# A change to a kernel

A Trainium2 kernel in raw Bass. Each change is traced through the code before it is run; then its result is given, and at the end why.

## The inputs

The reference program's inputs, by name, type and shape:

~~~text
x: float32 [8, 256, 256]
ctx_2048: float32 [8, 1601, 256]
mask_BxS2_bk0: bool [8, 1601]
L0_xattn_wq: float32 [256, 2048]
L0_xattn_wk: float32 [256, 512]
L0_xattn_wv: float32 [256, 512]
L0_xattn_wo: float32 [2048, 256]
L0_xattn_wk_ctx: float32 [256, 512]
L0_xattn_wv_ctx: float32 [256, 512]
L0_xattn_q_norm_w: float32 [128]
L0_xattn_k_norm_w: float32 [128]
L0_ffn_gate: float32 [8, 256]
L0_ffn_expert_bias: float32 [8]
L0_ffn_w1: float32 [8, 128, 256]
L0_ffn_w2: float32 [8, 256, 128]
L0_ffn_w3: float32 [8, 128, 256]
L0_ffn_shared_w1: float32 [128, 256]
L0_ffn_shared_w2: float32 [256, 128]
L0_ffn_shared_w3: float32 [128, 256]
L1_ffn_router_w: float32 [256, 8]
L1_ffn_gate_w: float32 [8, 256, 512]
L1_ffn_up_w: float32 [8, 256, 512]
L1_ffn_down_w: float32 [8, 512, 256]
~~~

## The kernel

This version passes the check below. Parts that the changes do not touch are left out, as marked.

~~~python
from contextlib import ExitStack
import concourse.bass as bass
from concourse import mybir
F32 = mybir.dt.float32
F32R = mybir.dt.float32r
BF16 = mybir.dt.bfloat16
U32 = mybir.dt.uint32
U8 = mybir.dt.uint8
ALU = mybir.AluOpType
ACT = mybir.ActivationFunctionType
AX = mybir.AxisListType
P = 128
B, L, D = 8, 256, 256
T = 1601
NH, NKV, HD = 16, 4, 128
GRP = NH // NKV
DC = D // P
TOK = B * L
NT = TOK // P
QT = L // P
CT = -(-T // P)
# ... lines 22 to 29 left out
E1, H1 = 8, 512
HC1 = H1 // P
ESLOTS = NT + E1 - 1
def scope(ctx, nc):
    sems = []
    def sb(name, shape, dt=F32):
        return ctx.enter_context(nc.sbuf_tensor(name, shape, dt))
    def psum(name, shape, dt=F32):
        return ctx.enter_context(nc.psum_tensor(name, shape, dt))
    def sem(name):
        sems.append(ctx.enter_context(nc.semaphore(name)))
        return sems[-1]
# ... lines 42 to 47 left out
            def _(pool):
                first = 0
                for n in range(len(nums)):
                    if n + 1 == len(nums) or nums[n + 1] != nums[n] + 1:
                        pool.sem_clear(range(nums[first], nums[n] + 1))
                        first = n + 1
    ctx.push(clear)
    return sb, psum, sem
def positive(count):
    return not (isinstance(count, int) and count <= 0)
NORM_TILES = 4
NORM_PARTS = NT // NORM_TILES
# ... lines 60 to 63 left out
    stats, _, stats_ready, var_ready, _, _ = memory
    tiles = range(part * NORM_TILES, (part + 1) * NORM_TILES)
# ... lines 66 to 71 left out
    _, var_eps, _, var_ready, eps_added, rstd_ready = memory
    tiles = slice(part * NORM_TILES, (part + 1) * NORM_TILES)
# ... lines 74 to 77 left out
GRAN = 1 + NKV
W1 = (2 * NKV + NH) * HD
LN_EPS, RMS_EPS = 1e-5, 1e-6
def self_projections(nc, x_sb, x_loaded, ident_loaded, half_made, w_dram, rope_dram, qw_dram, kw_dram, q_dram, k_dram, v_dram,
                     mean_var, rstd, half, ident):
    wq_d, wk_d, wv_d = w_dram
    with ExitStack() as ctx:
        sb, psum, sem = scope(ctx, nc)
# ... lines 86 to 92 left out
        xn = sb("xn1", [P, 2, D])
# ... lines 94 to 108 left out
        ps_x = psum("ps_x1", [P, 512])
        tab_loaded = sem("tab_loaded")
        w_hi_done, w_lo_done = sem("w1_hi_done"), sem("w1_lo_done")
        table_ready = sem("table_ready")
        xn_ready, xt_ready = sem("xn1_ready"), sem("xt1_ready")
# ... lines 114 to 118 left out
        v_copied, store_begun = sem("v1_copied"), sem("store1_begun")
        out_written = [sem(f"out1_written{j}") for j in range(GRAN)]
        v_written = [sem(f"v1_written{j}") for j in range(2)]
        NB = NT // 2
        LAST = NB - 1
        WPIECES = W1 // 512
        w_loaded = [sem(f"w1_loaded{j}") for j in range(WPIECES)]
# ... lines 126 to 130 left out
        LEAD = 4
        LASTG = 2 * GRAN
        CH = 3
        def exists(f, last):
            return not (last and f >= LASTG)
# ... lines 136 to 225 left out
                def normalise(t, slot):
                    tile = bass.ds(t, 1)
                    nc.vector.tensor_scalar(xn[:, slot, :], x_sb[:, tile, :].rearrange("p a n -> p (a n)"),
                                            mean_var[:, tile, 0], rstd[:, tile], ALU.subtract, ALU.mult).then_inc(xn_ready, 1)
# ... lines 230 to 399 left out
def context_projections(nc, ctx_dram, wk_dram, wv_dram, kw_dram, wo_dram, q_dram, k_dram, v_dram, half, ident, operands):
# ... lines 401 to 403 left out
    LAST = NB - 1
    END_BODIES = 3
    FIRST_BODIES = -(-CT // TB)
    LEAD = 2
# ... lines 408 to 410 left out
    _, _, _, _, _, wo_hi, wo_lo = operands
    with ExitStack() as ctx:
        sb, psum, sem = scope(ctx, nc)
# ... lines 414 to 439 left out
        t_done, k_copied, v_copied, store_begun = sem("t2_done"), sem("k2_copied"), sem("v2_copied"), sem("store2_begun")
# ... lines 441 to 443 left out
        def exists(t, last):
            return not (last and t >= TB)
        with nc.Block() as block:
# ... lines 447 to 483 left out
                def load(i, p):
                    act.sem_inc(load_begun, 1)
                    act.dma_start(c_raw[:, p % 2, :, :], ctx_dram[bass.ds((i * 2 + p) * 2, 2)].rearrange("t p c n -> p t (c n)")).then_inc(c_loaded[p % 2], 16)
# ... lines 487 to 543 left out
            def _(dve):
# ... lines 545 to 557 left out
                def normalise(i, t):
                    dve.wait_ge(rms_done, i * TB + t + 1)
                    if positive(i * TB + t - TB + 1):
                        dve.wait_ge(t_done, i * TB + t - TB + 1)
                    nc.vector.tensor_tensor(normed[:, t % TB, :].rearrange("p (h d) -> p h d", h=NKV),
                                            ps_k[:, t % TB, :].rearrange("p (h d) -> p h d", h=NKV),
                                            rms[:, t % TB, :].unsqueeze(2).to_broadcast([P, NKV, HD]), ALU.mult).then_inc(normed_done, 1)
# ... lines 565 to 597 left out
            def _(pool):
                def root(i, t):
                    pool.wait_ge(sum_done, i * TB + t + 1)
                    pool.sem_inc(sum_taken, 1)
                    nc.gpsimd.tensor_scalar(sq_mean[:, t, :], sq_sum[:, t, :], 1.0 / HD, RMS_EPS, ALU.mult, ALU.add).then_inc(mean_done, 1)
                    pool.wait_ge(mean_done, i * TB + t + 1)
                    if positive(i * TB + t - TB + 1):
                        pool.wait_ge(normed_done, i * TB + t - TB + 1)
                    nc.gpsimd.tensor_tensor(rms[:, t, :], sq_mean[:, t, :], half[:, 0:NKV], ALU.pow).then_inc(rms_done, 1)
                for t in range(TB):
                    root(0, t)
                with pool.Fori(1, NB) as i:
                    for t in range(TB):
                        root(i, t)
# ... lines 612 to 658 left out
RING = 4
# ... lines 660 to 666 left out
    sb, _, sem = scope(ctx, nc)
# ... lines 668 to 670 left out
    raw_q, raw_k, _, kq_loaded, _, _, _ = operands
# ... lines 672 to 674 left out
    _, _, raw_v, _, v_loaded, _, _ = operands
    sp.dma_start(raw_v[:, :], v_dram[bass.ds(it, 1)].rearrange("a p k n -> p (a k n)")).then_inc(v_loaded, 16)
def attention(nc, q_dram, k_dram, v_dram, x_sb, ident, ident_bf, mask_bf, operands):
    raw_q, raw_k, raw_v, kq_loaded, v_loaded, wo_hi, wo_lo = operands
    with ExitStack() as ctx:
        sb, psum, sem = scope(ctx, nc)
# ... lines 681 to 715 left out
        LAST = BG // BODY_IT - 1
# ... lines 717 to 720 left out
        with nc.Block() as block:
            @block.sync
            def _(sp):
                with sp.Fori(1, BG) as it:
                    sp.wait_ge(kq_hi, it * KQ_PIECES)
                    sp.wait_ge(kq_lo, it * KQ_PIECES)
                    load_kq(sp, it, q_dram, k_dram, operands)
                    sp.wait_ge(vv_hi, it * V_PIECES)
                    sp.wait_ge(vv_lo, it * V_PIECES)
                    load_v(sp, it, v_dram, operands)
# ... lines 731 to 913 left out
            def _(pool):
                def normalise(i, n):
                    _, qt, _ = head(i, n)
                    pool.wait_ge(inv_ready, i * 16 + n + 1)
                    pool.sem_inc(norm_begun, 1)
                    for p in range(4):
                        lo, hi = score_cols(qt, p)
                        hi = min(hi, NKV_USED)
                        nc.gpsimd.tensor_scalar(prob[:, n % PB, lo:hi], prob[:, n % PB, lo:hi],
                                                inv_sum[:, n % PB:n % PB + 1], 1.0, ALU.mult, ALU.mult).then_inc(norm_done, 1)
# ... lines 924 to 959 left out
            def _(pe):
# ... lines 961 to 976 left out
                def transposes(i, u, c):
# ... lines 978 to 983 left out
                    for blk in blocks_of(qt, c):
                        keys = keys_of(blk)
                        for j in range(2):
                            at = (blk % 2) * 256 + j * P
# ... lines 988 to 1051 left out
                    body(i, i == LAST)
                project(LAST, BODY_U - 1)
GT = 4
# ... lines 1055 to 1061 stand in the diff
        norm = norm_memory(sb, sem, "norm2")
        w_raw = sb("w4_raw", [P, 3, E0, D])
        w_bf = sb("w4_bf", [P, 3, E0, D], BF16)
        sw = sb("w4_shared", [P, 3, D])
        gate = sb("gate4", [P, DC, E0])
        bias = sb("bias4", [P, E0])
        xn = sb("xn4", [P, NT, D])
        xt = sb("xt4", [P, DC, TOK])
        score = sb("score4", [P, NT, E0])
        biased = sb("biased4", [P, NT, E0])
        best = sb("best4", [P, NT, 8])
# ... lines 1073 to 1092 left out
        h3_f = sb("h3_4_f", [P, N])
        act_f = sb("act4_f", [P, N])
# ... lines 1095 to 1101 stand in the diff
        ps_b = psum("ps_b4", [P, 1024], BF16)
        ps_y = psum("ps_y4", [P, 2, 512])
        turned = [ps_h1[:, 0, :], ps_h1[:, 1, :], ps_h3[:, :], ps_y[:, 1, :]]
        w_loaded = [sem(f"w4_loaded{e}") for e in range(E0)]
        sw_loaded, gate_loaded = sem("sw4_loaded"), sem("gate4_loaded")
        w_cast = sem("w4_cast")
        xn_ready, xt_ready, xt_copied = sem("xn4s"), sem("xt4s"), sem("xt4_copied")
# ... lines 1109 to 1114 left out
        silu_ready, act_ready = sem("silu4s"), sem("act4s")
        expf_ready, denf_ready, invf_ready, siluf_ready = sem("exp4fs"), sem("den4fs"), sem("inv4fs"), sem("silu4fs")
# ... lines 1117 to 1123 stand in the diff
        with nc.Block() as block:
            @block.sync
            def _(sp):
                sp.dma_start(gate[:, :, :], gate_dram.rearrange("(c p) e -> p c e", p=P)).then_inc(gate_loaded, 16)
                sp.dma_start(bias[:, :], bias_dram.rearrange("(a e) -> a e", a=1).to_broadcast([P, E0])).then_inc(gate_loaded, 16)
                for n, w in enumerate((sw1_dram, sw3_dram)):
                    sp.dma_start(sw[:, n, :].rearrange("p (c h) -> p c h", c=DC), w.rearrange("(c p) h -> p c h", p=P)).then_inc(sw_loaded, 16)
                sp.dma_start(sw[:, 2, :], sw2_dram).then_inc(sw_loaded, 16)
                for e in range(E0):
                    for n, w in enumerate((w1_dram, w3_dram)):
# ... lines 1134 to 1147 stand in the diff
                        nc.gpsimd.tensor_copy(w_bf[:, n, e, :], w_raw[:, n, e, :]).then_inc(w_cast, 1)
                def scale(i, e):
                    if positive(i * E0 + e - 1):
                        pool.wait_ge(xbt_ready, i * E0 + e - 1)
                    pool.sem_inc(scale_begun, 1)
# ... lines 1153 to 1234 left out
            def _(dve):
                def choose():
# ... lines 1237 to 1251 left out
                    places = iota[:, 0:E0].unsqueeze(1).to_broadcast([P, NT, E0])
# ... lines 1253 to 1347 left out
            def _(pe):
                def turn(g):
# ... lines 1350 to 1352 left out
                    for t in range(2):
                        for c in range(DC):
                            at = (t * DC + c) * P
# ... lines 1356 to 1376 left out
                def hidden(i, s):
# ... lines 1378 to 1396 left out
                def add(t, a, b, first=False, last=False):
# ... lines 1398 to 1454 left out
                with pe.Fori(1, NG - 1) as i:
                    group(i, False)
# ... lines 1457 to 1463 stand in the diff
    KP = CT * P
    SL = 4
    RINGC = 4
    PIECES = [(0, 4), (4, 8), (8, 12), (12, CT)]
    with ExitStack() as ctx:
        sb, psum, sem = scope(ctx, nc)
# ... lines 1470 to 1479 left out
        xn = sb("xn5", [P, 2, D])
# ... lines 1481 to 1491 left out
        ps_s = psum("ps_s5", [P, SL, 512])
        ps_t = psum("ps_t5", [P, 2, 512])
        ps_o = psum("ps_o5", [P, 2, 512])
# ... lines 1495 to 1501 stand in the diff
        sum_ready, recip_ready, inv_ready = sem("sum5"), sem("recip5"), sem("inv5")
        pt_ready, hi_done, lo_done, pv_done, x_added = sem("pt5"), sem("pt5_his"), sem("pt5_los"), sem("pv5"), sem("x5_added")
        def exists(n, last):
            return not (last and n >= UB)
# ... lines 1506 to 1509 left out
        with nc.Block() as block:
# ... lines 1511 to 1588 left out
            def _(act):
# ... lines 1590 to 1611 left out
                def high(i, u, c):
# ... lines 1613 to 1617 left out
                    nc.scalar.activation(pt_hi[:, k % RINGC, 0:w], ps_t[:, k % 2, 0:w], ACT.Copy).then_inc(hi_done, 1)
                def high_x(i, v):
                    act.wait_ge(xt_ready, i * UB + v + 1)
# ... lines 1621 to 1626 stand in the diff
                    high_x(0, v)
                for x in range(4):
# ... lines 1629 to 1636 left out
                def body(i, last):
                    for u in range(UB):
                        for s in range(SL):
# ... lines 1640 to 1645 left out
                                split_t(i, u // 2 + 2, x)
                            if s % 2 == 1 and not (last and u >= 2):
# ... lines 1648 to 1657 stand in the diff
                    tile = bass.ds(i * UB + v, 1)
                    if positive(i * UB + v - 1):
                        dve.wait_ge(xt_ready, i * UB + v - 1)
                    nc.vector.tensor_scalar(xn[:, v % 2, :], x_sb[:, tile, :].rearrange("p a n -> p (a n)"),
                                            mean_var[:, tile, 0], rstd_scaled[:, tile], ALU.subtract, ALU.mult).then_inc(xn_ready, 1)
# ... lines 1663 to 1704 left out
                def scale_rstd(first, end):
                    dve.wait_ge(norm[-1], end)
                    tiles = slice(first * NORM_TILES, end * NORM_TILES)
# ... lines 1708 to 1763 left out
            def _(pe):
# ... lines 1765 to 1829 left out
                def body(i, last):
                    for u in range(UB):
                        for s in range(SL):
# ... lines 1833 to 1837 left out
                            if exists(u + 2, last):
                                scores(i, u + 2, s)
                body(0, False)
                with pe.Fori(1, LAST) as i:
# ... lines 1842 to 1849 stand in the diff
        router = sb("router6", [P, DC, E1])
        xn = sb("xn6", [P, NT, D])
        xt = sb("xt6", [P, 2, 2 * DC * P])
        score = sb("score6", [P, NT, E1])
        best = sb("best6", [P, NT, 8])
# ... lines 1855 to 1860 left out
        share_int = sb("share6_int", [P, E1])
        slots = sb("slots6", [P, E1])
        slots_upto = sb("slots_upto6", [P, E1, E1])
        end = sb("end6", [P, E1])
        first_slot = sb("first_slot6", [P, E1])
# ... lines 1866 to 1886 stand in the diff
                sp.dma_start(router[:, :, :], router_dram.rearrange("(c p) e -> p c e", p=P)).then_inc(router_loaded, 16)
                for dst, src in zip(weights, weights_dram):
                    sp.dma_start(dst[:, :, :, :], src.rearrange("e (c p) n -> p e c n", p=P)).then_inc(w_loaded, 16)
            @block.vector
            def _(dve):
# ... lines 1892 to 1895 left out
                for t in range(NT):
                    if t % NORM_TILES == 0:
                        part = t // NORM_TILES
                        if part + 1 < NORM_PARTS:
# ... lines 1900 to 1905 stand in the diff
                    nc.vector.max(best[:, t, :], score[:, t, :]).then_inc(maxed, 1)
                dve.wait_ge(maxed, NT)
# ... lines 1908 to 1914 stand in the diff
                nc.vector.tensor_tensor(onehot[:, :, :], iota[:, 0:E1].unsqueeze(1).to_broadcast([P, NT, E1]),
                                        best_f[:, :].unsqueeze(2).to_broadcast([P, NT, E1]), ALU.is_equal).then_inc(is_own, 1)
                dve.wait_ge(is_own, 1)
                nc.vector.tensor_copy(onehot_bf[:, :, :], onehot[:, :, :]).then_inc(is_own_bf, 1)
# ... lines 1919 to 1932 left out
                nc.vector.tensor_scalar(first_row[:, :], first_slot[:, :], float(P), None, ALU.mult).then_inc(first_rows, 1)
                dve.wait_ge(first_rows, 1)
                nc.vector.tensor_tensor(row[:, :, :], ps_n[:, 0:NT * E1].rearrange("p (t e) -> p t e", t=NT),
                                        first_row[:, :].unsqueeze(1).to_broadcast([P, NT, E1]), ALU.add).then_inc(rows, 1)
# ... lines 1937 to 1945 stand in the diff
                nc.vector.tensor_reduce(passed_n[:, :], passed[:, :, :], AX.X, ALU.add).then_inc(passed_s, 1)
                dve.wait_ge(passed_s, 1)
# ... lines 1948 to 1955 stand in the diff
                def turn(g):
                    pe.wait_ge(xn_ready, 2 * g + 2)
                    if g >= 2:
                        pe.wait_ge(xt_copied, g - 1)
# ... lines 1960 to 1973 left out
                pe.wait_ge(is_own_bf, 1)
                nc.tensor.matmul(ps_n[:, 0:NT * E1], upper_bf[:, :], onehot_bf[:, :, :].rearrange("p t e -> p (t e)"), start=True, stop=False, skip_group_check=True)
                for t in range(NT):
# ... lines 1977 to 1982 stand in the diff
                    act.wait_ge(xt_ready, g + 1)
                    if g >= 2:
                        act.wait_ge(logits, g - 1)
                    nc.scalar.activation(xt[:, g % 2, :], ps_t[:, g % 2, :], ACT.Copy).then_inc(xt_copied, 1)
                act.wait_ge(logits, NT // 2)
# ... lines 1988 to 2169 stand in the diff
        ident = sb("ident", [P, P])
        ident_bf = sb("ident_bf", [P, P], BF16)
        iota = sb("iota", [P, P])
        upper_bf = sb("upper_bf", [P, P], BF16)
        ones_bf = sb("ones_bf", [P, P], BF16)
        causal_bf = sb("causal_bf", [P, P], BF16)
        half = sb("half", [P, 64])
        mean_var = sb("mean_var", [P, NT, 2])
        rstd = sb("rstd", [P, NT])
        upper = sb("upper", [P, P])
        causal = sb("causal", [P, P])
        ident_loaded, x_loaded, consts_loaded, half_made, made = sem("ident_loaded"), sem("x_loaded"), sem("consts_loaded"), sem("half_made"), sem("consts_made")
        with nc.Block() as block:
            @block.sync
            def _(sp):
                sp.dma_start(ident[:, :], ident_dram).then_inc(ident_loaded, 16)
                sp.dma_start(x_sb[:, :, :], x_dram.rearrange("b (t p) d -> p (b t) d", p=P)).then_inc(x_loaded, 16)
                for dst, src in ((iota, iota_dram), (upper, upper_dram), (causal, causal_dram)):
                    sp.dma_start(dst[:, :], src).then_inc(consts_loaded, 16)
            @block.vector
            def _(dve):
                nc.vector.memset(half[:, :], -0.5).then_inc(half_made, 1)
        self_projections(nc, x_sb, x_loaded, ident_loaded, half_made, (wq, wk, wv), rope_dram, q_norm_w, k_norm_w, q_dram, k_dram, v_dram, mean_var, rstd, half, ident)
        with nc.Block() as block:
            @block.vector
            def _(dve):
                nc.vector.memset(ones_bf[:, :], 1.0).then_inc(made, 1)
                dve.wait_ge(consts_loaded, 48)
                dve.wait_ge(ident_loaded, 16)
                for dst, src in ((ident_bf, ident), (upper_bf, upper), (causal_bf, causal)):
                    nc.vector.tensor_copy(dst[:, :], src[:, :]).then_inc(made, 1)
                dve.wait_ge(made, 4)
        with ExitStack() as attention_ctx:
# ... lines 2203 to 2220 stand in the diff
    import numpy as np
    import concourse.bacc as bacc
    from concourse.bass_utils import run_bass_kernel_spmd
    context = np.zeros((B, TP, D), np.float32)
# ... lines 2225 to 2238 left out
        ("ident", np.eye(P, dtype=np.float32)), ("iota", np.tile(np.arange(P, dtype=np.float32), (P, 1))),
# ... lines 2240 to 2250 left out
~~~

## The check

Each version is built for the chip and then run in the instruction-level simulator with its race detector on. The run must end, and the outputs must be finite and agree with the reference within bounds. A version can fail by a data race, a semaphore race, a deadlock, NaN or inf, wrong values, a read of memory that it has not written, or a refusal by the build. The simulator fills memory that was never written with NaN and refuses most reads of bytes that still belong to an earlier tile. The race detector takes semaphore waits and drains, with what follows from them, as order. Queue order serves between TensorE's matmuls and transposes, except in the row-tile case below; on another engine it does not order a compute instruction's write after an earlier compute instruction's read, whatever the distance. It also counts as data races, when nothing orders them, two engines on one PSUM bank and 32-partition quadrant, reads included; two matmuls from different row tiles of one tiling mode into one bank and quadrant; and two Pool instructions in which different Q7 cores both read or both write the same 16 partitions, the cores being counted from each operand's start partition. A wait on an engine's compute instruction covers its earlier compute instructions. Most reads of SBUF or PSUM bytes last written under another tensor's name are refused, padding included.

## Change 1, to the kernel above

~~~diff
--- before.py
+++ after.py
@@ -1055,7 +1055,7 @@
 NG = NT // GT
 EXP_FLOOR = -44.0
 def moe_two_of_eight(nc, x_sb, gate_dram, bias_dram, w1_dram, w3_dram, w2_dram, sw1_dram, sw3_dram, sw2_dram,
-                     mean_var, rstd, half, ident, ident_bf, iota, sorted_dram):
+                     mean_var, rstd, half, ident, ident_bf, iota):
     with ExitStack() as ctx:
         sb, psum, sem = scope(ctx, nc)
         N = GT * P
@@ -1095,7 +1095,6 @@
         y_bf = sb("y4_bf", [P, 2, 2 * D], BF16)
         score_exp = sb("score_exp4", [P, NT, E0])
         score_den = sb("score_den4", [P, NT, E0])
-        zeros = sb("zeros4", [P, D])
         ps_acc = psum("ps_acc4", [P, 2, 512])
         ps_h1 = psum("ps_h1_4", [P, 2, 512])
         ps_h3 = psum("ps_h3_4", [P, 512])
@@ -1117,7 +1116,6 @@
         score_exps, score_dens = sem("score_exp4s"), sem("score_den4s")
         y_done, y_copied, y_last_copied, summed, x_added = sem("y4"), sem("y4_copied"), sem("y4_last_copied"), sem("summed4"), sem("x4_added")
         shared_done = sem("shared4")
-        zeros_ready, zeroed = sem("zeros4s"), sem("zeroed4")
         STEPS = E0 + 1
         LASTS = STEPS - 1
         PAIRS = NT // 2
@@ -1134,14 +1132,10 @@
                         sp.dma_start(w_raw[:, n, e, :].rearrange("p (c h) -> p c h", c=DC),
                                      w[e].rearrange("(c p) h -> p c h", p=P)).then_inc(w_loaded[e], 16)
                     sp.dma_start(w_raw[:, 2, e, :], w2_dram[e]).then_inc(w_loaded[e], 16)
-                sp.wait_ge(zeros_ready, 1)
-                sp.dma_start(sorted_dram.rearrange("(s p) d -> p s d", p=P), zeros[:, :].unsqueeze(1).to_broadcast([P, ESLOTS, D])).then_inc(zeroed, 16)
-                sp.wait_ge(zeroed, 16)
             @block.gpsimd
             def _(pool):
                 for part in range(NORM_PARTS):
                     norm_rstd(nc, pool, mean_var, rstd, half, norm, part)
-                nc.gpsimd.memset(zeros[:, :], 0.0).then_inc(zeros_ready, 1)
                 for e in range(E0):
                     pool.wait_ge(w_loaded[e], 16 * 3)
                     for n in range(3):
@@ -1457,7 +1451,7 @@
                 group(NG - 1, True)
                 sums(NG - 1, LASTS, 0)
                 sums(NG - 1, LASTS, 1)
-def memory_attention(nc, x_sb, ctx_t_dram, ctx_dram, mask_dram, mean_var, rstd, half, ident):
+def memory_attention(nc, x_sb, ctx_t_dram, ctx_dram, mask_dram, x_rows, rows_written, mean_var, rstd, half, ident):
     UB = 2 * QT
     NB = NT // UB
     LAST = NB - 1
@@ -1495,7 +1489,7 @@
         norm = norm_memory(sb, sem, "norm3")
         t_loaded, r_loaded, m_loaded = [sem(f"t5_loaded{x}") for x in range(4)], [sem(f"r5_loaded{x}") for x in range(4)], [sem(f"m5_loaded{j}") for j in range(2)]
         th_done, tl_done, rh_done, rl_done = sem("t5_hi"), sem("t5_lo"), sem("r5_hi"), sem("r5_lo")
-        mask_begun = sem("mask5_begun")
+        mask_begun, store_begun = sem("mask5_begun"), sem("store5_begun")
         zeroed, row0_ready, pen_ready, scaled = sem("zeroed5"), sem("row0_5s"), sem("pen5s"), sem("rstd5s")
         xn_ready, xt_ready, xt_hi_done, xt_lo_done = sem("xn5s"), sem("xt5s"), sem("xt5_his"), sem("xt5_los")
         scores_ready, max_ready, neg_max_ready, exp_done = sem("scores5"), sem("max5"), sem("neg_max5s"), sem("exp5")
@@ -1621,6 +1615,11 @@
                     if positive((i * UB + v - 1) * SL):
                         act.wait_ge(scores_ready, (i * UB + v - 1) * SL)
                     nc.scalar.activation(xt_hi[:, v % 2, :, :], ps_o[:, v % 2, D:2 * D].rearrange("p (c n) -> p c n", c=DC), ACT.Copy).then_inc(xt_hi_done, 1)
+                def store_rows(i, u):
+                    at = i * UB + u
+                    act.wait_ge(x_added, at + 1)
+                    act.sem_inc(store_begun, 1)
+                    act.dma_start(x_rows[bass.ds(at * P, P), :], x_sb[:, bass.ds(at, 1), :].rearrange("p a n -> p (a n)")).then_inc(rows_written, 16)
                 for x in range(4):
                     split_t(0, 0, x)
                 for v in range(2):
@@ -1648,10 +1647,16 @@
                                 split_r(i, u // 2 + 1, x)
                             if s == 2 and exists(u + 3, last):
                                 high_x(i, u + 3)
+                            if s == 3 and u >= 2:
+                                store_rows(i, u - 2)
+                            elif s == 3 and positive(i):
+                                store_rows(i - 1, u + 2)
                 body(0, False)
                 with act.Fori(1, LAST) as i:
                     body(i, False)
                 body(LAST, True)
+                for u in range(2, UB):
+                    store_rows(LAST, u)
             @block.vector
             def _(dve):
                 def normalise(i, v):
@@ -1842,8 +1847,9 @@
                     body(i, False)
                 body(LAST, True)
 TO_INT = 1.5 * 2.0 ** 23
-def route_to_slots(nc, x_sb, router_dram, weights_dram, weights, w_loaded, sorted_dram, mean_var, rstd, half, ident, upper_bf, ones_bf, iota,
-                   place, expert_of, max_prob):
+FACTS = 4
+def route_to_slots(nc, x_sb, router_dram, weights_dram, weights, w_loaded, mean_var, rstd, half, ident, upper_bf, ones_bf, iota,
+                   read_at, write_at, fact, expert_of):
     with ExitStack() as ctx:
         sb, psum, sem = scope(ctx, nc)
         norm = norm_memory(sb, sem, "norm4")
@@ -1866,21 +1872,35 @@
         first_row = sb("first_row6", [P, E1])
         row = sb("row6", [P, NT, E1])
         own_row = sb("own_row6", [P, NT, E1])
-        place_f = sb("place_f6", [P, NT])
+        place = sb("place6", [P, NT])
+        slot_part = sb("slot_part6", [P, NT])
+        slot_int = sb("slot_int6", [P, NT])
+        slot = sb("slot6", [P, NT])
+        lane = sb("lane6", [P, NT])
+        in_slot = sb("in_slot6", [P, NT, ESLOTS])
+        in_lane = sb("in_lane6", [P, NT, P])
+        token = sb("token6", [P, NT])
+        own = sb("own6", [P, NT, FACTS])
+        facts = sb("facts6", [P, NT, FACTS, ESLOTS])
+        holds = sb("holds6", [P, ESLOTS])
+        beyond = sb("beyond6", [P, ESLOTS])
         passed = sb("passed6", [P, ESLOTS, E1])
         passed_n = sb("passed_n6", [P, ESLOTS])
         passed_min = sb("passed_min6", [P, ESLOTS])
         ps_t = psum("ps_t6", [P, 2, 512])
         ps_l = psum("ps_l6", [P, NT * E1])
         ps_n = psum("ps_n6", [P, (NT + 1) * E1])
-        router_loaded, upto_ready = sem("router6_loaded"), sem("upto6s")
+        ps_f = psum("ps_f6", [P, FACTS * ESLOTS])
+        router_loaded, upto_ready, tokens_made = sem("router6_loaded"), sem("upto6s"), sem("tokens6_made")
         xn_ready, xt_ready, xt_copied, logits, scored = sem("xn6s"), sem("xt6s"), sem("xt6_copied"), sem("logits6"), sem("scored6")
         choice_begun, maxed, indexed, idx_f = sem("choice6_begun"), sem("best6s"), sem("best6_at"), sem("best6_f")
-        prob_copied, is_own, is_own_bf, counted = sem("prob6"), sem("onehot6s"), sem("onehot6_bfs"), sem("counted6")
+        own_set, is_own, is_own_bf, counted = sem("own6s"), sem("onehot6s"), sem("onehot6_bfs"), sem("counted6")
         shared, share_rounded, slots_ready, upto_slots, ends = sem("share6s"), sem("share6_ints"), sem("slots6s"), sem("slots_upto6s"), sem("end6s")
-        first_slots, first_rows, rows, own_rows, places = sem("first_slot6s"), sem("first_row6s"), sem("row6s"), sem("own_row6s"), sem("place_f6s")
-        place_ready, compared, passed_s, passed_max, table_ready = sem("place6"), sem("passed6s"), sem("passed_n6s"), sem("passed_min6s"), sem("expert_of6")
-        scattered = sem("scattered6")
+        first_slots, first_rows, rows, own_rows, places = sem("first_slot6s"), sem("first_row6s"), sem("row6s"), sem("own_row6s"), sem("place6s")
+        slot_parts, slot_rounded, slot_ready, lanes = sem("slot_part6s"), sem("slot_int6s"), sem("slot6s"), sem("lane6s")
+        in_slots, facts_ready, in_lanes, held = sem("in_slot6s"), sem("facts6s"), sem("in_lane6s"), sem("held6")
+        fact_ready, beyond_ready, holds_ready, at_ready = sem("fact6s"), sem("beyond6s"), sem("holds6s"), sem("at6s")
+        compared, passed_s, passed_max, table_ready = sem("passed6s"), sem("passed_n6s"), sem("passed_min6s"), sem("expert_of6")
         with nc.Block() as block:
             @block.sync
             def _(sp):
@@ -1900,6 +1920,9 @@
                             norm_mean_var(nc, dve, x_sb, mean_var, norm, part + 1)
                         dve.wait_ge(norm[-1], part + 1)
                     nc.vector.tensor_scalar(xn[:, t, :], x_sb[:, t, :], mean_var[:, t, 0:1], rstd[:, t:t + 1], ALU.subtract, ALU.mult).then_inc(xn_ready, 1)
+                dve.wait_ge(tokens_made, 1)
+                for n, src in enumerate((token[:, :], mean_var[:, :, 0], rstd[:, :])):
+                    nc.vector.tensor_copy(own[:, :, n], src).then_inc(own_set, 1)
                 dve.wait_ge(scored, 1)
                 dve.sem_inc(choice_begun, 1)
                 for t in range(NT):
@@ -1908,7 +1931,7 @@
                 dve.sem_inc(choice_begun, 1)
                 for t in range(NT):
                     nc.vector.max_index(best_at[:, t, :], best[:, t, :], score[:, t, :]).then_inc(indexed, 1)
-                nc.vector.tensor_copy(max_prob[:, :], best[:, :, 0]).then_inc(prob_copied, 1)
+                nc.vector.tensor_copy(own[:, :, 3], best[:, :, 0]).then_inc(own_set, 1)
                 dve.wait_ge(indexed, NT)
                 nc.vector.tensor_copy(best_f[:, :], best_at[:, :, 0]).then_inc(idx_f, 1)
                 dve.wait_ge(idx_f, 1)
@@ -1937,9 +1960,26 @@
                 dve.wait_ge(rows, 1)
                 nc.vector.tensor_tensor(own_row[:, :, :], row[:, :, :], onehot[:, :, :], ALU.mult).then_inc(own_rows, 1)
                 dve.wait_ge(own_rows, 1)
-                nc.vector.tensor_reduce(place_f[:, :], own_row[:, :, :], AX.X, ALU.add).then_inc(places, 1)
+                nc.vector.tensor_reduce(place[:, :], own_row[:, :, :], AX.X, ALU.add).then_inc(places, 1)
                 dve.wait_ge(places, 1)
-                nc.vector.tensor_copy(place[:, :], place_f[:, :]).then_inc(place_ready, 1)
+                nc.vector.tensor_scalar(slot_part[:, :], place[:, :], 1.0 / P, (P - 1) / (2 * P), ALU.mult, ALU.subtract).then_inc(slot_parts, 1)
+                dve.wait_ge(slot_parts, 1)
+                nc.vector.tensor_scalar(slot_int[:, :], slot_part[:, :], TO_INT, None, ALU.add).then_inc(slot_rounded, 1)
+                dve.wait_ge(slot_rounded, 1)
+                nc.vector.tensor_scalar(slot[:, :], slot_int[:, :], TO_INT, None, ALU.subtract).then_inc(slot_ready, 1)
+                dve.wait_ge(slot_ready, 1)
+                nc.vector.scalar_tensor_tensor(lane[:, :], slot[:, :], -float(P), place[:, :], ALU.mult, ALU.add).then_inc(lanes, 1)
+                nc.vector.tensor_tensor(in_slot[:, :, :], iota[:, 0:ESLOTS].unsqueeze(1).to_broadcast([P, NT, ESLOTS]),
+                                        slot[:, :].unsqueeze(2).to_broadcast([P, NT, ESLOTS]), ALU.is_equal).then_inc(in_slots, 1)
+                dve.wait_ge(in_slots, 1)
+                dve.wait_ge(own_set, FACTS)
+                nc.vector.tensor_tensor(facts[:, :, :, :], in_slot[:, :, :].unsqueeze(2).to_broadcast([P, NT, FACTS, ESLOTS]),
+                                        own[:, :, :].unsqueeze(3).to_broadcast([P, NT, FACTS, ESLOTS]), ALU.mult).then_inc(facts_ready, 1)
+                dve.wait_ge(lanes, 1)
+                for part in range(NORM_PARTS):
+                    tiles = slice(part * NORM_TILES, (part + 1) * NORM_TILES)
+                    nc.vector.tensor_tensor(in_lane[:, tiles, :], iota[:, :].unsqueeze(1).to_broadcast([P, NORM_TILES, P]),
+                                            lane[:, tiles].unsqueeze(2).to_broadcast([P, NORM_TILES, P]), ALU.is_equal).then_inc(in_lanes, 1)
                 nc.vector.tensor_tensor(passed[:, :, :], iota[:, 0:ESLOTS].unsqueeze(2).to_broadcast([P, ESLOTS, E1]),
                                         end[:, :].unsqueeze(1).to_broadcast([P, ESLOTS, E1]), ALU.is_ge).then_inc(compared, 1)
                 dve.wait_ge(compared, 1)
@@ -1948,8 +1988,17 @@
                 nc.vector.tensor_scalar(passed_min[:, :], passed_n[:, :], float(E1 - 1), None, ALU.min).then_inc(passed_max, 1)
                 dve.wait_ge(passed_max, 1)
                 nc.vector.tensor_copy(expert_of[:, :], passed_min[:, :]).then_inc(table_ready, 1)
+                dve.wait_ge(held, 1)
+                nc.vector.tensor_copy(fact[:, :, :], ps_f[:, :].rearrange("p (n s) -> p n s", n=FACTS)).then_inc(fact_ready, 1)
+                dve.wait_ge(fact_ready, 1)
+                nc.vector.tensor_scalar(read_at[:, :], fact[:, 0, :], 1.0, 0.0, ALU.subtract, ALU.max).then_inc(at_ready, 1)
+                nc.vector.tensor_scalar(beyond[:, :], fact[:, 0, :], 0.0, float(2 * TOK), ALU.is_equal, ALU.mult).then_inc(beyond_ready, 1)
+                dve.wait_ge(beyond_ready, 1)
+                nc.vector.tensor_tensor(holds[:, :], beyond[:, :], fact[:, 0, :], ALU.add).then_inc(holds_ready, 1)
+                dve.wait_ge(holds_ready, 1)
+                nc.vector.tensor_scalar(write_at[:, :], holds[:, :], 1.0, None, ALU.subtract).then_inc(at_ready, 1)
                 dve.wait_ge(table_ready, 1)
-                dve.wait_ge(prob_copied, 1)
+                dve.wait_ge(at_ready, 2)
             @block.tensor
             def _(pe):
                 pe.wait_ge(router_loaded, 16)
@@ -1977,6 +2026,12 @@
                     last = nc.tensor.matmul(ps_n[:, (t + 1) * E1:].rearrange("p (n e) -> p n e", e=E1), ones_bf[:, :],
                                             onehot_bf[:, t:t + 1, :].to_broadcast([P, NT - t, E1]), start=False, stop=t == NT - 1, skip_group_check=True)
                 last.then_inc(counted, 1)
+                pe.wait_ge(facts_ready, 1)
+                for t in range(NT):
+                    if t % NORM_TILES == 0:
+                        pe.wait_ge(in_lanes, t // NORM_TILES + 1)
+                    last = nc.tensor.matmul(ps_f[:, :], in_lane[:, t, :], facts[:, t, :, :].rearrange("p n s -> p (n s)"), start=t == 0, stop=t == NT - 1)
+                last.then_inc(held, 1)
             @block.scalar
             def _(act):
                 for g in range(NT // 2):
@@ -1988,182 +2043,161 @@
                 nc.scalar.activation(score[:, :, :], ps_l[:, :].rearrange("p (t e) -> p t e", t=NT), ACT.Sigmoid).then_inc(scored, 1)
             @block.gpsimd
             def _(pool):
+                nc.gpsimd.iota(token[:, :], [[P, NT]], base=1, channel_multiplier=1, allow_small_or_imprecise_dtypes=True).then_inc(tokens_made, 1)
                 for part in range(NORM_PARTS):
                     norm_rstd(nc, pool, mean_var, rstd, half, norm, part)
-                pool.wait_ge(xn_ready, NT)
-                pool.wait_ge(place_ready, 1)
-                for t in range(NT):
-                    nc.gpsimd.indirect_dma_start(sorted_dram, bass.IndirectOffsetOnAxis(ap=place[:, t:t + 1], axis=0), xn[:, t, :], None).then_inc(scattered, 16)
-                pool.wait_ge(scattered, 16 * NT)
-def moe_slots(nc, x_sb, weights, sorted_dram, y_dram, out_dram, ident, place, expert_of, max_prob, w_loaded):
+def moe_slots(nc, x_rows, rows_written, weights, out_rows, ident, read_at, write_at, fact, expert_of, w_loaded):
     gate_w, up_w, down_w = weights
+    RING = 4
+    LEAD = RING
     with ExitStack() as ctx:
         sb, psum, sem = scope(ctx, nc)
-        xs = sb("xs7", [P, 2, D])
+        xg = sb("xg7", [P, RING, D])
+        xn = sb("xn7", [P, 2, D])
         xt = sb("xt7", [P, 2, DC, P])
         sig = sb("sig7", [P, H1])
         silu = sb("silu7", [P, H1])
         hid = sb("hid7", [P, H1])
         ht = sb("ht7", [P, HC1, P])
-        y = sb("y7", [P, 2, D])
-        back = sb("back7", [P, NT, D])
+        made = sb("made7", [P, RING, D])
         ps_x = psum("ps_x7", [P, 512])
         ps_g = psum("ps_g7", [P, 512])
         ps_u = psum("ps_u7", [P, 512])
         ps_h = psum("ps_h7", [P, 512])
         ps_y = psum("ps_y7", [P, 2, 512])
-        xs_loaded = [sem(f"xs7_loaded{j}") for j in range(2)]
-        y_written = [sem(f"y7_written{j}") for j in range(2)]
-        io_begun = sem("io7_begun")
-        xt_ready, xt_copied, gate_done, up_done = sem("xt7s"), sem("xt7_copied"), sem("gate7"), sem("up7")
+        gathered = [sem(f"gathered7_{j}") for j in range(RING)]
+        written = [sem(f"written7_{j}") for j in range(RING)]
+        xn_ready, xt_ready, xt_copied, gate_done, up_done = sem("xn7s"), sem("xt7s"), sem("xt7_copied"), sem("gate7"), sem("up7")
         sig_ready, silu_ready, hid_ready, ht_ready, ht_copied = sem("sig7s"), sem("silu7s"), sem("hid7s"), sem("ht7s"), sem("ht7_copied")
-        y_done, y_copied = sem("y7s"), sem("y7_copied")
-        returned = [sem(f"returned7_{q}") for q in range(4)]
-        x_added, out_written = sem("x7_added"), sem("out_written")
-        Q = NT // 4
-        PAIRS = (ESLOTS - 3) // 2
-        def all_slots(engine, step):
-            for s in range(2):
-                step(s, s)
-            with engine.Fori(1, PAIRS) as i:
-                for j in range(2):
-                    step(i * 2 + j, j)
-            for s in range(2 * PAIRS, ESLOTS):
-                step(s, s % 2)
-        def exists(s):
-            return not isinstance(s, int) or s < ESLOTS
+        y_done, made_ready = sem("y7s"), sem("made7s")
         with nc.Block() as block:
-            @block.sync
-            def _(sp):
-                def load(s, j, n):
-                    if positive(n):
-                        sp.wait_ge(xt_ready, s - 1)
-                        sp.sem_inc(io_begun, 1)
-                    sp.dma_start(xs[:, j, :], sorted_dram[bass.ds(s * P, P), :]).then_inc(xs_loaded[j], 16)
-                def step(s, j):
-                    if exists(s + 3):
-                        load(s + 3, 1 - j, 1)
-                    sp.wait_ge(y_copied, s + 1)
-                    sp.sem_inc(io_begun, 1)
-                    sp.dma_start(y_dram[bass.ds(s * P, P), :], y[:, j, :]).then_inc(y_written[j], 16)
-                load(0, 0, 0)
-                load(1, 1, 0)
-                load(2, 0, 1)
-                all_slots(sp, step)
-                for q in range(4):
-                    sp.wait_ge(x_added, (q + 1) * Q)
-                    sp.dma_start(out_dram[:, q * Q:(q + 1) * Q, :], x_sb[:, q * Q:(q + 1) * Q, :]).then_inc(out_written, 16)
-                sp.wait_ge(out_written, 16 * 4)
+            @block.gpsimd
+            def _(pool):
+                def gather(s):
+                    nc.gpsimd.indirect_dma_start(xg[:, s % RING, :], None, x_rows,
+                                                 bass.IndirectOffsetOnAxis(ap=read_at[:, s:s + 1], axis=0)).then_inc(gathered[s % RING], 16)
+                pool.wait_ge(rows_written[0], rows_written[1])
+                for s in range(LEAD):
+                    gather(s)
+                for s in range(ESLOTS):
+                    pool.wait_ge(made_ready, s + 1)
+                    nc.gpsimd.indirect_dma_start(out_rows, bass.IndirectOffsetOnAxis(ap=write_at[:, s:s + 1], axis=0), made[:, s % RING, :], None,
+                                                 bounds_check=TOK - 1, oob_is_err=False).then_inc(written[s % RING], 16)
+                    if s + LEAD < ESLOTS:
+                        gather(s + LEAD)
+                for j in range(RING):
+                    pool.wait_ge(written[j], 16 * ((ESLOTS + RING - 1 - j) // RING))
             @block.tensor
             def _(pe):
-                def turn_x(s, j):
-                    pe.wait_ge(xs_loaded[j], 16 * (s // 2 + 1))
-                    if positive(s):
+                def turn_x(s):
+                    pe.wait_ge(xn_ready, s + 1)
+                    if s >= 1:
                         pe.wait_ge(xt_copied, s)
                     for c in range(DC):
-                        last = nc.tensor.transpose(ps_x[:, c * P:c * P + P], xs[:, j, c * P:c * P + P], ident[:, :])
+                        last = nc.tensor.transpose(ps_x[:, c * P:c * P + P], xn[:, s % 2, c * P:c * P + P], ident[:, :])
                     last.then_inc(xt_ready, 1)
                 def expert(s):
-                    return pe.value_load(expert_of[0:1, bass.ds(s, 1)], min_val=0, max_val=E1 - 1)
-                def hidden(s, j, e):
+                    return pe.value_load(expert_of[0:1, s:s + 1], min_val=0, max_val=E1 - 1)
+                def hidden(s, e):
                     pe.wait_ge(xt_copied, s + 1)
-                    if positive(s):
+                    if s >= 1:
                         pe.wait_ge(hid_ready, s)
                     for ps, w, done in ((ps_g, gate_w, gate_done), (ps_u, up_w, up_done)):
                         for c in range(DC):
-                            last = nc.tensor.matmul(ps[:, :], xt[:, j, c, :], w[:, bass.ds(e, 1), c, :].rearrange("p a n -> p (a n)"),
+                            last = nc.tensor.matmul(ps[:, :], xt[:, s % 2, c, :], w[:, bass.ds(e, 1), c, :].rearrange("p a n -> p (a n)"),
                                                     start=c == 0, stop=c == DC - 1)
                         last.then_inc(done, 1)
                 def turn_h(s):
                     pe.wait_ge(hid_ready, s + 1)
-                    if positive(s):
+                    if s >= 1:
                         pe.wait_ge(ht_copied, s)
                     for c in range(HC1):
                         last = nc.tensor.transpose(ps_h[:, c * P:c * P + P], hid[:, c * P:c * P + P], ident[:, :])
                     last.then_inc(ht_ready, 1)
-                def output(s, j, e):
+                def output(s, e):
                     pe.wait_ge(ht_copied, s + 1)
-                    if positive(s - 1):
-                        pe.wait_ge(y_copied, s - 1)
+                    if s >= 2:
+                        pe.wait_ge(made_ready, s - 1)
                     for c in range(HC1):
-                        last = nc.tensor.matmul(ps_y[:, j, 0:D], ht[:, c, :], down_w[:, bass.ds(e, 1), c, :].rearrange("p a n -> p (a n)"),
+                        last = nc.tensor.matmul(ps_y[:, s % 2, 0:D], ht[:, c, :], down_w[:, bass.ds(e, 1), c, :].rearrange("p a n -> p (a n)"),
                                                 start=c == 0, stop=c == HC1 - 1)
                     last.then_inc(y_done, 1)
-                def step(s, j):
+                turn_x(0)
+                turn_x(1)
+                pe.wait_ge(w_loaded[0], w_loaded[1])
+                hidden(0, expert(0))
+                turn_h(0)
+                hidden(1, expert(1))
+                for s in range(ESLOTS):
                     e = expert(s)
-                    if exists(s + 2):
+                    if s + 2 < ESLOTS:
                         e_ahead = expert(s + 2)
-                        turn_x(s + 2, j)
-                    output(s, j, e)
-                    if exists(s + 1):
+                        turn_x(s + 2)
+                    output(s, e)
+                    if s + 1 < ESLOTS:
                         turn_h(s + 1)
-                    if exists(s + 2):
-                        hidden(s + 2, j, e_ahead)
-                turn_x(0, 0)
-                turn_x(1, 1)
-                pe.wait_ge(w_loaded[0], w_loaded[1])
-                hidden(0, 0, expert(0))
-                turn_h(0)
-                hidden(1, 1, expert(1))
-                all_slots(pe, step)
+                    if s + 2 < ESLOTS:
+                        hidden(s + 2, e_ahead)
             @block.scalar
             def _(act):
-                def copy_x(s, j):
+                def copy_x(s):
                     act.wait_ge(xt_ready, s + 1)
-                    if positive(s - 1):
+                    if s >= 2:
                         act.wait_ge(up_done, s - 1)
-                    nc.scalar.activation(xt[:, j, :, :], ps_x[:, 0:D].rearrange("p (c n) -> p c n", c=DC), ACT.Copy).then_inc(xt_copied, 1)
+                    nc.scalar.activation(xt[:, s % 2, :, :], ps_x[:, 0:D].rearrange("p (c n) -> p c n", c=DC), ACT.Copy).then_inc(xt_copied, 1)
                 def squash(s):
                     act.wait_ge(gate_done, s + 1)
-                    if positive(s):
+                    if s >= 1:
                         act.wait_ge(silu_ready, s)
                     nc.scalar.activation(sig[:, :], ps_g[:, :], ACT.Sigmoid).then_inc(sig_ready, 1)
-                def step(s, j):
-                    if exists(s + 1):
+                copy_x(0)
+                copy_x(1)
+                squash(0)
+                for s in range(ESLOTS):
+                    if s + 1 < ESLOTS:
                         squash(s + 1)
-                    if exists(s + 2):
-                        copy_x(s + 2, j)
-                    act.wait_ge(y_done, s + 1)
-                    if positive(s - 1):
-                        act.wait_ge(y_written[j], 16 * (s // 2))
-                        act.sem_inc(io_begun, 1)
-                    nc.scalar.activation(y[:, j, :], ps_y[:, j, 0:D], ACT.Copy).then_inc(y_copied, 1)
-                copy_x(0, 0)
-                copy_x(1, 1)
-                squash(0)
-                all_slots(act, step)
+                    if s + 2 < ESLOTS:
+                        copy_x(s + 2)
             @block.vector
             def _(dve):
-                def step(s, j):
+                def normalise(s):
+                    dve.wait_ge(gathered[s % RING], 16 * (s // RING + 1))
+                    if s >= 2:
+                        dve.wait_ge(xt_ready, s - 1)
+                    nc.vector.tensor_scalar(xn[:, s % 2, :], xg[:, s % RING, :], fact[:, 1, s:s + 1], fact[:, 2, s:s + 1],
+                                            ALU.subtract, ALU.mult).then_inc(xn_ready, 1)
+                def finish(s):
+                    dve.wait_ge(y_done, s + 1)
+                    if s >= RING:
+                        dve.wait_ge(written[s % RING], 16 * (s // RING))
+                    nc.vector.scalar_tensor_tensor(made[:, s % RING, :], ps_y[:, s % 2, 0:D], fact[:, 3, s:s + 1], xg[:, s % RING, :],
+                                                   ALU.mult, ALU.add).then_inc(made_ready, 1)
+                normalise(0)
+                normalise(1)
+                for s in range(ESLOTS):
                     dve.wait_ge(sig_ready, s + 1)
                     nc.vector.tensor_tensor(silu[:, :], ps_g[:, :], sig[:, :], ALU.mult).then_inc(silu_ready, 1)
                     dve.wait_ge(silu_ready, s + 1)
                     dve.wait_ge(up_done, s + 1)
-                    if positive(s):
+                    if s >= 1:
                         dve.wait_ge(ht_ready, s)
                     nc.vector.tensor_tensor(hid[:, :], ps_u[:, :], silu[:, :], ALU.mult).then_inc(hid_ready, 1)
+                    if s + 2 < ESLOTS:
+                        normalise(s + 2)
                     dve.wait_ge(ht_ready, s + 1)
-                    if positive(s):
+                    if s >= 1:
                         dve.wait_ge(y_done, s)
                     nc.vector.tensor_copy(ht[:, :, :], ps_h[:, :].rearrange("p (c n) -> p c n", c=HC1)).then_inc(ht_copied, 1)
-                all_slots(dve, step)
-                for t in range(NT):
-                    dve.wait_ge(returned[t // Q], 16 * Q)
-                    nc.vector.scalar_tensor_tensor(x_sb[:, t, :], back[:, t, :], max_prob[:, t:t + 1], x_sb[:, t, :], ALU.mult, ALU.add).then_inc(x_added, 1)
-            @block.gpsimd
-            def _(pool):
-                for j in range(2):
-                    pool.wait_ge(y_written[j], 16 * ((ESLOTS + 1 - j) // 2))
-                for t in range(NT):
-                    nc.gpsimd.indirect_dma_start(back[:, t, :], None, y_dram, bass.IndirectOffsetOnAxis(ap=place[:, t:t + 1], axis=0)).then_inc(returned[t // Q], 16)
+                    if s >= 1:
+                        finish(s - 1)
+                finish(ESLOTS - 1)
 def program(nc, x_dram, ctx_dram, ctx_t_dram, mask_dram, wq, wk, wv, wo, wk_ctx, wv_ctx, q_norm_w, k_norm_w,
             gate, expert_bias, w1, w3, w2, sw1, sw3, sw2, router_w, gate_w, up_w, down_w,
             ident_dram, iota_dram, upper_dram, causal_dram, rope_dram, out_dram):
     q_dram = nc.dram_tensor("q_scratch", (BG, P, GRP, L), F32).ap()
     k_dram = nc.dram_tensor("k_scratch", (BG, P, NK), F32).ap()
     v_dram = nc.dram_tensor("v_scratch", (BG, P, KB, HD), F32).ap()
-    sorted_dram = nc.dram_tensor("sorted_scratch", (ESLOTS * P, D), F32).ap()
-    y_dram = nc.dram_tensor("y_scratch", (ESLOTS * P, D), F32).ap()
+    x_rows = nc.dram_tensor("x_rows_scratch", (TOK, D), F32).ap()
     with ExitStack() as ctx:
         sb, _, sem = scope(ctx, nc)
         x_sb = sb("x_sb", [P, NT, D])
@@ -2203,18 +2237,21 @@
             operands = attention_operands(attention_ctx, nc)
             context_projections(nc, ctx_t_dram, wk_ctx, wv_ctx, k_norm_w, wo, q_dram, k_dram, v_dram, half, ident, operands)
             attention(nc, q_dram, k_dram, v_dram, x_sb, ident, ident_bf, causal_bf, operands)
-        moe_two_of_eight(nc, x_sb, gate, expert_bias, w1, w3, w2, sw1, sw3, sw2, mean_var, rstd, half, ident, ident_bf, iota, sorted_dram)
-        memory_attention(nc, x_sb, ctx_t_dram, ctx_dram, mask_dram, mean_var, rstd, half, ident)
+        moe_two_of_eight(nc, x_sb, gate, expert_bias, w1, w3, w2, sw1, sw3, sw2, mean_var, rstd, half, ident, ident_bf, iota)
+        rows_written = sem("rows_written")
+        memory_attention(nc, x_sb, ctx_t_dram, ctx_dram, mask_dram, x_rows, rows_written, mean_var, rstd, half, ident)
         gate_sb = sb("gate_w", [P, E1, DC, H1])
         up_sb = sb("up_w", [P, E1, DC, H1])
         down_sb = sb("down_w", [P, E1, HC1, D])
-        place = sb("place", [P, NT], U32)
+        read_at = sb("read_at", [P, ESLOTS], U32)
+        write_at = sb("write_at", [P, ESLOTS], U32)
+        fact = sb("fact", [P, FACTS, ESLOTS])
         expert_of = sb("expert_of", [P, ESLOTS], U32)
-        max_prob = sb("max_prob", [P, NT])
         w_loaded = sem("w6_loaded")
-        route_to_slots(nc, x_sb, router_w, (gate_w, up_w, down_w), (gate_sb, up_sb, down_sb), w_loaded, sorted_dram, mean_var, rstd, half, ident, upper_bf, ones_bf, iota, place, expert_of, max_prob)
-        moe_slots(nc, x_sb, (gate_sb, up_sb, down_sb), sorted_dram, y_dram, out_dram.rearrange("b (t p) d -> p (b t) d", p=P),
-                  ident, place, expert_of, max_prob, (w_loaded, 3 * 16))
+        route_to_slots(nc, x_sb, router_w, (gate_w, up_w, down_w), (gate_sb, up_sb, down_sb), w_loaded, mean_var, rstd, half, ident, upper_bf, ones_bf, iota,
+                       read_at, write_at, fact, expert_of)
+        moe_slots(nc, x_rows, (rows_written, 16 * NT), (gate_sb, up_sb, down_sb), out_dram.rearrange("b l d -> (b l) d"),
+                  ident, read_at, write_at, fact, expert_of, (w_loaded, 3 * 16))
 def kernel(x, ctx_2048, mask_BxS2_bk0, L0_xattn_wq, L0_xattn_wk, L0_xattn_wv, L0_xattn_wo, L0_xattn_wk_ctx, L0_xattn_wv_ctx,
            L0_xattn_q_norm_w, L0_xattn_k_norm_w, L0_ffn_gate, L0_ffn_expert_bias, L0_ffn_w1, L0_ffn_w2, L0_ffn_w3,
            L0_ffn_shared_w1, L0_ffn_shared_w2, L0_ffn_shared_w3, L1_ffn_router_w, L1_ffn_gate_w, L1_ffn_up_w, L1_ffn_down_w):
~~~

### Trace

1. Hunks in order.
 - `moe_two_of_eight`: loses `sorted_dram`, `zeros`, `zeros_ready`, `zeroed`, a Pool memset and an SP store.
 - `memory_attention`: gains `x_rows`, `rows_written`, `store_begun` and `store_rows` on the ACT queue.
 - `route_to_slots`: scatter removed; adds `token`, `own`, `slot`, `lane`, `in_slot`, `in_lane`, `facts`, PSUM `ps_f`, and outputs `read_at`, `write_at`, `fact`.
 - `moe_slots`: unrolled over ESLOTS; adds `xg`, `xn`, `made`, gathers from `x_rows`, scatters into `out_rows`; SP block and `back` removed.
 - `program`: new scratch, `rows_written`, persistent tensors.

2. Constants: TOK = 2048, NT = 16, NORM_PARTS = 4, UB = 4, NB = 4, LAST = 3, ESLOTS = 23, DC = 2, HC1 = 4.

3. Removed zeroing. Did anything still wait on `zeros_ready` or `zeroed`? The two printed waits went with them. `sorted_dram` has no remaining reader, so unwritten padding rows no longer matter.

4. `store_rows` counts. Body 0: u = 2, 3 store tiles 0, 1; u = 0, 1 are skipped because `positive(0)` is false. Body 1: u = 0, 1 take `(0)*4 + u + 2` = 2, 3, then tiles 4, 5. Body 2: 6 to 9. Body 3: 10 to 13, and the tail `range(2, UB)` gives 14, 15. Sixteen stores of 16 each make 256, which is `16 * NT`. All in-flight stores share one semaphore, but only the full total is waited for, so the Trainium skill's DMA warning about intermediate counts does not bite.

5. Does a store read a finished tile? It waits `x_added` at `at + 1`. The line that increments `x_added` is left out; the semaphore is unchanged and its use fits one per tile. No printed line writes `x_sb` after that: the old final add is gone. Could ACT block itself? At (i, u, s = 3) it waits for tile u - 2, two units behind, while PE runs `scores(i, u + 2, s)`. For a block, ACT duties that the add of tile u - 2 needs, directly or through what stands ahead of it on another engine, would have to come after s = 3 of unit u; the visible `high_x(i, u + 3)` points the other way. The deciding lines are omitted; nothing printed shows a cycle.

6. Lifetime of `rows_written`. It is made in the outer scope, so the clear at the end of `memory_attention` does not touch it. Pool waits for 256 before any gather in `moe_slots`. Rows: store writes `x_rows[at*P + p]`, and x is loaded as `(b t) p`, hence row = t*128 + p. `iota` with `[[P, NT]]`, base 1, multiplier 1 gives token = 1 + p + 128t. These agree, with one added.

7. Route, DVE part. The three `own` copies follow `tokens_made` and the last `norm[-1]` wait; the fourth follows `maxed`. `own_set` reaches 4 = FACTS before `facts`. Rounding: place/128 - 127/256 equals slot + (2*lane - 127)/256, within ±0.497 of slot; adding 1.5*2^23 rounds to slot with no tie. `lane` = place - 128*slot is exact. Each dependent instruction waits on its producer; `lanes` is waited before `in_lane`.

8. Is `facts` legal? Its operands have free dims [16, 4, 23], three per partition, with steps (23, 0, 1) and (4, 1, 0). The Trainium skill speaks of three 3-D patterns for the two-tensor layout and takes partitions apart as a channel count, so three free dims fit. Both inputs start at partition 0.

9. `ps_f`: 92 fp32 columns, 368 bytes. If allocation packs it with `ps_l` (512 B) and `ps_n` (544 B), the sum is 1424 bytes, one bank. Would its `start=True` hurt another group or collide with a reader? The Trainium skill says the first matmul clears bits of the whole bank, not data. `ps_n` ended with `stop` at t = 15, and DVE's printed read of `ps_n` (`row`) precedes `facts_ready`, which PE waits for. ACT's read of `ps_l` precedes `scored`. DVE reads `ps_f` only after `held`. No collision in either layout.

10. The matmul: for lane m, column (n, s), the sum over p and t picks the one token with that lane and slot, times 1.0. Token numbers up to 2048 are carried by fp32 operands. Empty places give exactly 0 in all four facts. PE waits `in_lanes` 1, 2, 3, 4 at t = 0, 4, 8, 12.

11. Indices. Filled: read_at = token - 1, write_at = token - 1. Empty: read_at = max(-1, 0) = 0, a written row; `beyond` = 4096, write_at = 4095, above `bounds_check` 2047 with `oob_is_err=False`, so the write is dropped. Are in-range scatter indices unique? Each token has one place, so yes, within and across the 23 scatters. Every output row is written once. `at_ready` must be 2 before the block ends.

12. Space: gate, up and down take 98,304 bytes and x_sb 16,384. Printed route tensors such as `xn6` 16,384, `in_lane` 8,192 and `facts` 5,888 leave the total far below 208 KiB.

13. Ring in `moe_slots`. gather(s+4) overwrites `xg[s%4]`; Pool has waited `made_ready` s + 1, and `finish(s)` is the last reader, with `normalise(s)` earlier on DVE. `finish(s)` overwrites `made[s%4]` after `written` 16*(s//4): s = 4 needs 16, s = 22 needs 80, the five scatters 2, 6, 10, 14, 18. `normalise(22)` needs `gathered[2]` = 96, six gathers. Final waits: 6, 6, 6, 5 scatters for j = 0..3, adding to 23. Each semaphore has one DMA outstanding, since the next is issued only after the wait on the former was passed.

14. Deadlock by hand. Pool issues gathers 0–3. DVE normalises 0, 1; PE does turn_x 0, 1; ACT copies both and squashes 0 after hidden(0). DVE s = 0: silu, hid, normalise(2) with `xt_ready` 1, then `ht_ready` 1 from turn_h(0), then ht copy. PE: hidden(1), turn_x(2), output(0), turn_h(1) after hid of s = 1. DVE s = 1: `y_done` 1, ht copy, finish(0). Middle, DVE s = 10: normalise(12) needs gather(12), released by finish(8), done in trip 9. PE output(10) needs `made_ready` 9, finish(8). Last: output(22) needs `ht_copied` 23 and `made_ready` 21, finish(20) in trip 21; then finish(22). No cycle.

15. Same-engine reuse, where queue order does not count. `silu` rewrite: `sig_ready` follows hidden(s), which waited `hid_ready` s, so the earlier read is ordered. `hid` waits `ht_ready` s, `ht` waits `y_done` s, `xn` waits `xt_ready` s - 1, `xt` waits `up_done` s - 1, `sig` waits `silu_ready` s. PSUM: `ps_x` by `xt_copied`, `ps_g` and `ps_u` by `hid_ready`, `ps_h` by `ht_copied`, `ps_y[s%2]` by `made_ready` s - 1. All are whole banks. ACT and DVE read `ps_g` in turn through `sig_ready`.

16. Operands. `finish` has one PSUM tensor, an SBUF tensor and an fp32 `[P,1]` scalar; `normalise` has two fp32 scalars. Gathers and scatters are issued from Pool, where indirect DMA belongs. Result = y*prob + x, as before. `value_load` now occurs about 46 times on PE; register reuse is the builder's and is not shown.

17. Weighing. No printed access is unordered, no count is off, and no unwritten byte is read. The riskiest new access is the gather of `x_rows`, closed by `pool.wait_ge(rows_written[0], rows_written[1])` at 256. Remaining doubt lies in the omitted `x_added` line and ACT schedule, and in the builder's handling of the unrolled loads and dropped rows. The forecast is a pass.

Verdict before the run: it passes the check (chance of passing: 75 in 100).

### Result

The version passed the check. It also gave the right result on a Trainium2 chip.

## Why change 1 passed

A near version deadlocked:

~~~text
DeadlockException: Deadlock detected!
simulate(): machine quiescent with 5 timeline(s) still parked — deadlock:
  Core 0: PL waits for DVE, DVE waits for PL.
  The program has branches, so an instruction said to be still to come may never run.
  Core 0: PL is stuck at I-43609 (RegisterMove, just before kernel.py:2084): made7s (Sem243) is 0 and must be >= 1. DVE I-45767 (TensorScalarPtr, kernel.py:2173) would add 1, but comes 4 instructions after I-45761, where DVE is stuck; 22 more instructions would add to it.
[cut]
~~~

From that version to this one:

~~~diff
--- before.py
+++ after.py
@@ -2050,5 +2050,5 @@
     gate_w, up_w, down_w = weights
     RING = 4
-    LEAD = RING - 1
+    LEAD = RING
     with ExitStack() as ctx:
         sb, psum, sem = scope(ctx, nc)
~~~

The riskiest place is the gather ring in `moe_slots`. DVE trip `s` calls `normalise(s + 2)` before `finish(s - 1)`, and Pool issues `gather(s + LEAD)` only after `pool.wait_ge(made_ready, s + 1)`.

With `LEAD = RING`, which is 4, gathers 0 to 3 go out before any `made_ready` wait. In trip 1 `normalise(3)` finds gather 3 already issued, so `finish(0)` can follow. In general `normalise(s + 2)` needs `made_ready` at `s - 1`, that is `finish(s - 2)`, which ran in trip `s - 1`.

The near version had `LEAD = RING - 1`, which is 3. Gather 3 then came after `made_ready` reached 1, which only `finish(0)` supplies, and `finish(0)` stands behind `normalise(3)` on DVE. The message fits: Pool is stuck with `made7s` at 0 and needing 1, and I-45767, which would add 1, comes 4 instructions after I-45761, where DVE is stuck. DVE's own wait is cut off; it is likely `dve.wait_ge(gathered[s % RING], ...)` for `s = 3`. The 22 further increments match 23 slots.

Four is also safe for reuse: gather `s + 4` overwrites the buffer of slot `s` only after `finish(s)`, its last reader. The rule comes from the code; the message confirms the cycle.

The trace in hindsight. The forecast was right. Step 14 decided it: it starts from "Pool issues gathers 0–3" and, for the middle trip, has `normalise(12)` "released by finish(8), done in trip 9". Step 13 closes the other side, reuse of the ring. Step 14 does not spell out `normalise(3)` in trip 1, the place where the near version stopped, and step 17 ranks the `x_rows` gather as riskiest instead of the lead.

Step 5 rested on left-out lines ("the deciding lines are omitted"), and step 16 left register reuse for about 46 loads to the builder. The simulator pass settles both for that check; the right result on the chip is separate evidence for that run.

To carry over. When a ring of prefetched buffers is refilled only after a consumer's last step, check on the first trips that the consumer's earlier-placed reads need no refill which that later step must release; here the lead had to be 4, not 3.
